# A change to a kernel

A Trainium2 kernel in raw Bass. Each change is traced through the code before it is run; then its result is given, and at the end why.

## The inputs

From the reference program:

~~~python
kernel_name = 'mk_flamingo_gated_d2_seqx_r8_4a60b0'
~~~

The reference program's inputs, by name, type and shape:

~~~text
x: float32 [32, 56, 256]
ctx_1024: float32 [32, 1500, 128]
mask_BxS2_bf1: bool [32, 1500]
g_xattn: float32 [2]
g_ffn: float32 [2]
L0_xattn_Wq: float32 [256, 256]
L0_xattn_bq: float32 [256]
L0_xattn_Wk: float32 [128, 256]
L0_xattn_bk: float32 [256]
L0_xattn_Wv: float32 [128, 256]
L0_xattn_bv: float32 [256]
L0_xattn_Wkv_dca: float32 [128, 512]
L0_xattn_bkv_dca: float32 [512]
L0_xattn_qn_w: float32 [16]
L0_xattn_qn_b: float32 [16]
L0_xattn_kn_w: float32 [16]
L0_xattn_kn_b: float32 [16]
L0_xattn_kn_dca_w: float32 [16]
L0_xattn_kn_dca_b: float32 [16]
L0_xattn_Wo: float32 [256, 256]
L0_xattn_bo: float32 [256]
L0_ffn_w_gate: float32 [704, 256]
L0_ffn_w_up: float32 [704, 256]
L0_ffn_w_down: float32 [256, 704]
L0_ffn_up_reorder_index: int32 [256]
L0_ffn_down_reorder_index: int32 [704]
L1_xattn_Wq: float32 [256, 2048]
L1_xattn_Wk: float32 [128, 1024]
L1_xattn_Wv: float32 [128, 1024]
L1_xattn_Wo: float32 [2048, 256]
L1_ffn_w_gate: float32 [256, 8]
L1_ffn_w1: float32 [8, 256, 1024]
L1_ffn_w2: float32 [8, 1024, 256]
~~~

## The kernel

This version passes the check below. Parts that the changes do not touch are left out, as marked.

~~~python
from contextlib import ExitStack
import math
import concourse.bass as bass
from concourse import mybir
from concourse.alu_op_type import AluOpType as ALU
ACT = mybir.ActivationFunctionType
AX = mybir.AxisListType
F32 = mybir.dt.float32
BF16 = mybir.dt.bfloat16
F16 = mybir.dt.float16
U32 = mybir.dt.uint32
I32 = mybir.dt.int32
U8 = mybir.dt.uint8
P = 128
BATCH, SEQ, D = 32, 56, 256
KEYS, DC = 1500, 128
PAIRS = BATCH // 2
TT = 2 * SEQ
NT = PAIRS
TOK = BATCH * SEQ
DK = D // P
# ... lines 22 to 30 left out
DCA = 16
# ... lines 32 to 38 left out
UP = 16.0
# ... lines 40 to 46 left out
        self.base = {"pro": 0, "first": len(prologue)}
# ... lines 48 to 60 left out
        self.start, at = {}, {"n": 0, **{r: 0 for r in free}}
# ... lines 62 to 76 left out
    def bank(self, part, key):
        return self.place(part, key) % 3
# ... lines 79 to 104 left out
def at_least(eng, sem, value):
    if isinstance(value, int) and value <= 0:
        return
    eng.wait_ge(sem, value)
def wait_alone(k, eng, sem, value):
    eng.wait_ge(sem, value).then_inc(k.waits_passed, 1)
class Chain:
    def __init__(self, eng, k):
        self.eng, self.k = eng, k
    def mark(self, ins):
        ins.then_inc(self.k.vec, 1)
        self.k.vec_marks += 1
        return self.k.vec_marks
    def settle(self):
        self.eng.wait_ge(self.k.vec, self.k.vec_marks)
class Kit:
# ... lines 121 to 126 left out
    def sems(self, *names):
        return [self.sem(n) for n in names]
    def sbuf(self, stack, name, shape, dt=F32):
        return stack.enter_context(self.nc.sbuf_tensor(name, shape, dt))
    def bank(self, n, rows, cols, at=0):
        lo = n * BANK + at
        return self.psum[rows[0]:rows[1], lo:lo + cols]
    def banks(self, n, count, rows, cols):
        return self.psum[rows[0]:rows[1], n * BANK:(n + count) * BANK].rearrange(
            "p (b c) -> p b c", c=BANK)[:, :, 0:cols]
def make_persistent(k):
    k.psum = k.keep.enter_context(k.nc.psum_tensor("psum", [P, 8 * BANK], F32))
    sb = lambda name, shape, dt=F32: k.sbuf(k.keep, name, shape, dt)
# ... lines 140 to 143 left out
    k.ones_row = sb("ones_row", [1, P])
# ... lines 145 to 157 left out
    k.norm = Norm(k)
    k.waits_passed = k.sem("waits_passed")
    with ExitStack() as s:
        k.normed = k.sbuf(s, "normed", [TT, NT, D])
# ... lines 162 to 183 left out
        self.turned, self.copied_a, self.copied_v = k.sems("turned", "copied_a", "copied_v")
    def start_turn(self, tiles_counted=False):
        self.base = self.runs * (NT // 4)
# ... lines 187 to 219 left out
class Norm(Turner):
# ... lines 221 to 232 left out
    def wait_tiles(self, eng, count):
        eng.wait_ge(self.tile, NT * (self.norms - 1) + count)
# ... lines 235 to 246 left out
    def rows(self, v, chain):
# ... lines 248 to 268 left out
    sb = lambda name, shape, dt=F32: k.sbuf(s, name, shape, dt)
# ... lines 270 to 322 left out
def setup(k):
    nc, i = k.nc, k.i
    norm = k.norm.start()
    (ld_x, ld_small, ld_w, consts, pool_own, w_ready, pe_small, small_ready, q_full, q_cen, q_log,
     q_rstd, q_var, q_hat, q_done, gates_rd, tails, q_read) = k.sems(
# ... lines 328 to 330 left out
    k.q_stacked, k.rows_loaded = k.sems("q_stacked", "a0_loaded")
    GROUP = 4 * TT
    with nc.Block() as block:
        @block.sync
        def _(sp):
# ... lines 336 to 338 left out
            sp.dma_start(k.wq[:, :, :], i["L0_xattn_Wq"].rearrange("(c p) n -> p c n", p=P)).then_inc(ld_w, 16)
            sp.dma_start(k.wk[:, :], i["L0_xattn_Wk"]).then_inc(ld_w, 16)
            sp.dma_start(k.wkv_d[:, :], i["L0_xattn_Wkv_dca"]).then_inc(ld_w, 16)
            sp.dma_start(k.wv[:, :], i["L0_xattn_Wv"]).then_inc(ld_w, 16)
            sp.dma_start(k.wo0[:, :, :], i["L0_xattn_Wo"].rearrange("(c p) n -> p c n", p=P)).then_inc(ld_w, 16)
            for m in range(HPAIRS):
                sp.dma_start(k.wo_par[HD0 * m:HD0 * (m + 1), :, :], i["L0_xattn_Wo"][
                    2 * HD0 * m:2 * HD0 * (m + 1), :].rearrange("(e d) n -> d e n", d=HD0)).then_inc(ld_w, 16)
# ... lines 347 to 351 left out
            for h in range(2):
# ... lines 353 to 356 left out
                for p in range(4):
                    for part, src in enumerate((k.q_hi, k.q_hi, k.q_lo)):
                        sp.dma_start(k.q_stack[32 * part:32 * part + 32, 4 * h + p, :],
                                     src[32 * p:32 * p + 32, h, :]).then_inc(k.q_stacked, 16)
            sp.wait_ge(tails, 32)
        @block.gpsimd
        def _(g):
# ... lines 364 to 368 left out
            g.affine_select(out=k.ident[:, :], in_=k.ident[:, :], compare_op=ALU.not_equal, fill=1.0,
                            base=0, pattern=[[-1, P]], channel_multiplier=1).then_inc(pool_own, 1)
            heads = k.same_head[:, :].rearrange("p (e d) -> p e d", d=HD0)
            blocks = ((heads, HD0, [[-HD0, 8], [0, HD0]]), (k.row_parity3[:, :, :], HD0, [[-2 * HD0, 3], [-HD0, 2]]))
            for ap, _height, first in blocks:
                g.affine_select(out=ap, in_=ap, compare_op=ALU.is_ge, fill=0.0, base=0, pattern=first,
                                channel_multiplier=1).then_inc(pool_own, 1)
            rep = k.rep16[:, :].rearrange("p (e d) -> p e d", d=HD0)
            g.affine_select(out=rep, in_=rep, compare_op=ALU.not_equal, fill=1.0, base=0,
                            pattern=[[0, 8], [-1, HD0]], channel_multiplier=1).then_inc(pool_own, 1)
# ... lines 379 to 384 left out
            g.memset(k.ones_row[:, :], 1.0).then_inc(pool_own, 1)
# ... lines 386 to 391 left out
            rows = lambda v: v.rearrange("(c p) -> p c", p=P)
            g.dma_start(k.bias_in[:, 0:2], rows(i["L0_xattn_bq"]), allow_slow_non_contiguous=True).then_inc(ld_small, 16)
            g.dma_start(k.bias_in[:, 2:4], rows(i["L0_xattn_bk"]), allow_slow_non_contiguous=True).then_inc(ld_small, 16)
            g.dma_start(k.bias_in[:, 4:6], rows(i["L0_xattn_bkv_dca"][0:D]), allow_slow_non_contiguous=True).then_inc(ld_small, 16)
            g.dma_start(k.bv_in[:, 0:2], rows(i["L0_xattn_bv"]), allow_slow_non_contiguous=True).then_inc(ld_small, 16)
            g.dma_start(k.bv_in[:, 2:4], rows(i["L0_xattn_bkv_dca"][D:2 * D]), allow_slow_non_contiguous=True).then_inc(ld_small, 16)
# ... lines 398 to 411 left out
        def _(v):
# ... lines 413 to 415 left out
            v.wait_ge(ld_w, 16 * (5 + HPAIRS))
# ... lines 417 to 423 left out
            for w, n in groups:
                w3 = w.rearrange("p (h d) -> p h d", d=HD0)
                v.tensor_tensor(w3, w3, k.wmean[:, n, :].unsqueeze(2).to_broadcast([P, HEADS, HD0]),
                                ALU.subtract).then_inc(w_ready, 1)
# ... lines 428 to 444 left out
            for n in range(8):
# ... lines 446 to 451 left out
                v.tensor_scalar(k.q_all[:, h, g * GROUP:(g + 1) * GROUP], k.qhat[:, n % 2, :],
                                k.lnwb[:, 0:1], k.lnwb[:, 1:2], ALU.mult, ALU.add).then_inc(q_done, 1)
# ... lines 454 to 457 left out
                v.tensor_tensor(k.q_lo[part], k.q_all[part], k.q_hi[part], ALU.subtract).then_inc(q_read, 1)
# ... lines 459 to 463 left out
        def _(pe):
# ... lines 465 to 470 left out
            pe.wait_ge(ld_w, 16 * (5 + HPAIRS))
# ... lines 472 to 477 left out
            norm.wait_all(pe)
# ... lines 479 to 498 left out
        def _(a):
# ... lines 500 to 506 left out
            for n in range(9):
                if n < 8:
# ... lines 509 to 513 left out
                    src = k.bank(n % 2, (0, P), GROUP)
# ... lines 515 to 558 left out
def slot0(part, odd, j, side):
    pieces = [(piece.split(".")[0], int(piece.split(".")[1])) for piece in SLOTS0[j][side]]
# ... lines 561 to 575 left out
def layer0_attention(k):
    nc, i = k.nc, k.i
    (full, free_a, free_v, m_full, m_free, s_full, shift_done, exp_done, pv_done, rstd, khat, hi_done, lo_done,
     q_forms, dup_rows, row_ready, o_read, rs_own, att_ready, resid_done, consts) = k.sems(
# ... lines 580 to 588 left out
    stacked = k.sems("a0_stacked0", "a0_stacked1")
# ... lines 590 to 606 left out
    with nc.Block() as block:
# ... lines 608 to 759 left out
        def read_values(copy, name, b, nxt, at):
            if name == "WD":
                dst, src = k.values_d[nxt][:, :], k.bank(at, (0, DCA), D)
# ... lines 763 to 765 left out
            dst, src = k.values[nxt][:, j:j + 2, :], k.bank(at, (0, CH0), 2 * D)
# ... lines 767 to 769 left out
        def _(a):
            def piece(part, pair, odd, name, b, batch):
# ... lines 772 to 777 left out
                elif name[0] == "K":
                    h = int(name[1])
                    for lo, hi, dca in spans(b):
                        c = 4 if dca else 2
                        a.activation(k.kc[:, h, b, lo:hi], k.bank(at, (0, P), hi - lo, lo), ACT.Identity,
                                     scale=k.lnwb[:, c:c + 1], bias=k.bias_w[:, c + h:c + h + 1])
# ... lines 784 to 792 left out
                elif name == "SD":
                    last = a.activation(k.probs_d[:, b, :], k.bank(at, (0, DCA), HALF), ACT.Exp,
                                        scale=SCALE0 / (UP * UP))
# ... lines 796 to 800 left out
            def inverse_root(read):
                wait_alone(k, a, free_a, read)
                a.activation(k.krs[:, :, :], k.krs[:, :, :], ACT.Exp, scale=-0.5).then_inc(rstd, 1)
# ... lines 804 to 807 left out
            def body(part, pair):
                for odd in range(2):
                    batch = 2 * pair + odd
                    for j in range(CHUNKS):
# ... lines 812 to 815 left out
                        a.activation(k.probs[j % 2][0:CH0, :, :], scores_bank((0, CH0)), ACT.Exp,
                                     scale=SCALE0 / (UP * UP)).then_inc(exp_done, 1)
# ... lines 818 to 835 left out
        def _(v):
# ... lines 837 to 863 left out
            def piece(part, pair, odd, name, b, batch):
# ... lines 865 to 889 left out
                else:
# ... lines 891 to 894 left out
                    v.scalar_tensor_tensor(out=row, in0=k.ytmp[:, :], scalar=k.gates[0:TT, 0:1],
                                           in1=row, op0=ALU.mult, op1=ALU.add).then_inc(resid_done, 1)
# ... lines 897 to 922 left out
        def _(g):
# ... lines 924 to 935 left out
            def diagonal(nb, nxt):
                g.tensor_tensor(
                    k.q_diag[nxt][0:PARTS, :, :, :],
                    k.q_stack[:, :, bass.ds(nb * SEQ, SEQ)].unsqueeze(2).to_broadcast([PARTS, HPAIRS, 2, SEQ]),
                    k.row_parity[:, :].unsqueeze(1).unsqueeze(3).to_broadcast([PARTS, HPAIRS, 2, SEQ]),
                    ALU.mult).then_inc(q_forms, 1)
            def blocks(nb):
                g.tensor_tensor(
                    k.q_block[:, :, :, :],
                    k.q_hi[:, :, bass.ds(nb * SEQ, SEQ)].unsqueeze(2).to_broadcast([P, 2, 8, SEQ]),
                    k.same_head[:, 0:P:HD0].unsqueeze(1).unsqueeze(3).to_broadcast([P, 2, 8, SEQ]),
# ... lines 947 to 971 left out
            clear_duplicates(0, ring.was_read("pro", 0, (1, "WD", 0)))
            pair_loop(g, body, UNROLL0)
HD1 = 128
KV = 8
QK_UP = 64.0
INNER = 704
IC = 6
ITAIL = INNER - 5 * P
IPAD = IC * P
IHALF = INNER // 2
FP8_MAX = 448.0
EXP_BITS = 0x7F800000
FP8_LEAST = 2.0 ** -6
FP8_MAGIC = 1.5 * 2.0 ** 20
def layer1_weights(k, s):
    k.qk_hi, k.qk_lo = (k.sbuf(s, n, [P, DK, HEADS, DC], F16) for n in ("qk_hi", "qk_lo"))
# ... lines 988 to 1001 stand in the diff
    k.up_mask = sb("up_mask", [P, D])
    k.down_mask = sb("down_mask", [P, IPAD])
    k.amax_w = sb("amax_w", [P, 2 * IC + DK])
    k.inv_w = sb("inv_w", [P, 2 * IC + DK])
    k.gate_scale = sb("gate_scale", [TT, IPAD])
    k.up_scale = sb("up_scale", [TT, IPAD])
    k.down_scale = sb("down_scale", [TT, D])
    k.qg_t = sb("qg_t", [P, DK, INNER], BF16)
    k.qu_t = sb("qu_t", [P, DK, INNER], BF16)
    k.qd_t = sb("qd_t", [P, IC, D], BF16)
    k.amax_x = sb("amax_x", [TT, NT])
    k.inv_x = sb("inv_x", [TT, NT])
    k.scale_x = sb("scale_x", [TT, NT])
    k.amax_t = sb("amax_t", [TT, NT])
    k.inv_t = sb("inv_t", [TT, NT])
    k.scale_t = sb("scale_t", [TT, NT])
    with ExitStack() as prep:
        k.wg = k.sbuf(prep, "wg", [P, IC, D])
# ... lines 1020 to 1027 stand in the diff
        k.kv1_t = k.sbuf(prep, "kv1_t", [HD1, KV, 2, DC])
        k.wq1_t = k.sbuf(prep, "wq1_t", [HD1, 2, D])
        k.product_up = [k.sbuf(prep, f"product_up{n}", [P, DK * DC + D]) for n in range(2)]
        with ExitStack() as tokens:
            k.xs = k.sbuf(tokens, "xs", [TT, NT, D])
            k.xm = k.sbuf(tokens, "xm", [TT, NT, D])
            k.qx = k.sbuf(tokens, "qx", [TT, NT, D], BF16)
        with ExitStack() as weights:
            k.wq1 = k.sbuf(weights, "wq1", [P, DK, HEADS * HD1])
            k.wk1 = k.sbuf(weights, "wk1", [DC, KV, HD1])
            k.wv1 = k.sbuf(weights, "wv1", [DC, KV, HD1])
            k.wo1 = k.sbuf(weights, "wo1", [HD1, HEADS, D])
    k.gate = sb("gate", [TT, NT, INNER])
    k.hidden = sb("hidden", [TT, NT, INNER])
    k.q_hidden = sb("q_hidden", [TT, 2, IPAD], BF16)
    k.qh_t = sb("qh_t", [P, 2, IC, TT], BF16)
    k.down_tmp = sb("down_tmp", [TT, 2, D])
def round_fp8(v, chain, value, magic, out):
    chain.mark(v.tensor_scalar(magic.bitcast(U32), value.bitcast(U32), EXP_BITS, None, ALU.bitwise_and))
    chain.settle()
    chain.mark(v.tensor_scalar(magic, magic, FP8_LEAST, FP8_MAGIC, ALU.max, ALU.mult))
    chain.settle()
    chain.mark(v.tensor_tensor(value, value, magic, ALU.add))
    chain.settle()
    return v.tensor_tensor(out, value, magic, ALU.subtract)
# ... lines 1053 to 1064 stand in the diff
        return k.bank((2, 7)[m % 2], (0, P), BANK)
    def chunk(c):
        return P if c < IC - 1 else ITAIL
# ... lines 1068 to 1083 stand in the diff
            sp.dma_start(k.wo1[:, :, :], i["L1_xattn_Wo"].rearrange("(h p) n -> p h n", p=P)).then_inc(ld1, 16)
# ... lines 1085 to 1101 stand in the diff
                g.tensor_tensor(k.qk_lo[:, :, m, :], k.product_up[m % 2][:, 0:D].rearrange("p (c n) -> p c n", n=DC),
                                k.qk_hi[:, :, m, :], ALU.subtract).then_inc(qk_split, 1)
# ... lines 1104 to 1117 stand in the diff
                    for c in range(DK):
                        last = pe.transpose(turned_weights(h)[:, D + c * P:D + (c + 1) * P],
                                            k.wq1[:, c, h * P:(h + 1) * P], k.ident[:, :])
                    last.then_inc(w_turned, 1)
                if h >= 1:
                    m = h - 1
                    pe.wait_ge(w_copied, m + 1)
                    if m >= 2:
                        pe.wait_ge(w_read, 2 * (m - 1))
                    for c in range(DK):
                        pe.matmul(product(m)[:, c * P:(c + 1) * P], k.wq1_t[:, m % 2, c * P:(c + 1) * P],
                                  k.kv1_t[:, m // 2, 0, :], start=True, stop=True)
                    pe.matmul(product(m)[:, D:2 * D], k.kv1_t[:, m // 2, 1, :], k.wo1[:, m, :],
# ... lines 1131 to 1147 stand in the diff
                              start=True, stop=True).then_inc(counted, 1)
                    n += 1
            pe.wait_ge(w_read, 2 * HEADS)
            n = 0
            for src, outer, inner in ((k.qg, IC, DK), (k.qu, IC, DK), (k.qd, DK, IC)):
                pe.wait_ge(wq_done, (k.qg, k.qu, k.qd).index(src) + 1)
                for c in range(inner):
                    if n >= 2:
                        pe.wait_ge(turned_read, n - 1)
                    for o in range(outer):
                        rows = chunk(o) if outer == IC else P
                        last = pe.transpose(turn_bank(k, n)[:, o * P:o * P + rows],
                                            src[0:rows, o, c * P:(c + 1) * P], k.ident_bf[0:rows, 0:rows])
                    last.then_inc(turned, 1)
                    n += 1
# ... lines 1163 to 1170 stand in the diff
                    last.then_inc(turned, 1)
                    n += 1
        @block.scalar
        def _(a):
            def copy_turned(h):
                a.wait_ge(w_turned, h + 1)
                if h >= 2:
                    a.wait_ge(w_full, h - 1)
                if h % 2 == 0:
                    a.activation(k.kv1_t[:, h // 2, :, :].rearrange("p n d -> p (n d)"), turned_weights(h)[:, 0:D],
                                 ACT.Identity)
                a.activation(k.wq1_t[:, h % 2, :], turned_weights(h)[:, D:2 * D], ACT.Identity).then_inc(w_copied, 1)
            def copy_product(m):
                a.wait_ge(w_full, m + 1)
                qk = product(m)[:, 0:D].rearrange("p (c n) -> p c n", n=DC)
                if m >= 2:
                    a.wait_ge(qk_split, 2 * (m - 1))
                a.activation(k.qk_hi[:, :, m, :], qk, ACT.Identity, scale=QK_UP).then_inc(qk_copied, 1)
                a.activation(k.vo_hi[:, m, :], product(m)[:, D:2 * D], ACT.Identity, scale=QK_UP).then_inc(qk_copied, 1)
                a.activation(k.product_up[m % 2][:, :], product(m), ACT.Identity, scale=QK_UP).then_inc(qk_copied, 1)
                a.wait_ge(qk_copied, 3 * m + 3).then_inc(w_read, 2)
            for h in range(HEADS + 1):
                if h < HEADS:
                    copy_turned(h)
# ... lines 1195 to 1253 stand in the diff
                tmp = k.wtmp[:, 0:pieces * size].rearrange("p (c n) -> p c n", n=size)
                mb = mask[:, 0:size].unsqueeze(1).to_broadcast([P, pieces, size])
                at_least(v, wq_done, m)
                chain.mark(v.tensor_tensor(tmp, w[:, :, :], mb, ALU.mult))
                chain.settle()
                chain.mark(v.tensor_reduce(k.amax_w[:, at:at + pieces], tmp, AX.X, ALU.max,
                                           apply_absolute_value=True))
                chain.settle()
                chain.mark(v.reciprocal(k.inv_w[:, at:at + pieces], k.amax_w[:, at:at + pieces]))
                chain.mark(v.tensor_scalar(k.amax_w[:, at:at + pieces], k.amax_w[:, at:at + pieces],
                                           1.0 / FP8_MAX, None, ALU.mult))
                chain.settle()
                for c in range(pieces):
                    chain.mark(v.tensor_scalar(w[:, c, :], w[:, c, :], k.inv_w[:, at + c:at + c + 1],
                                               FP8_MAX, ALU.mult, ALU.mult))
# ... lines 1269 to 1274 stand in the diff
            spread_column("down_scale", k.amax_w[:, 2 * IC:], DK, k.down_scale, TT)
            chain.mark(v.tensor_scalar(k.down_scale[:, :], k.down_scale[:, :], k.gates[0:TT, 2:3], None,
                                       ALU.mult))
            norm.vector(v, chain)
            norm.wait_tiles(v, NT)
            m = 0
            for dst, counts, pieces, width in ((k.qg_t, k.up_count, DK, INNER), (k.qu_t, k.up_count, DK, INNER),
                                               (k.qd_t, k.down_count, IC, D)):
                for c in range(pieces):
                    v.wait_ge(turned, m + 1)
                    v.tensor_scalar(dst[:, c, :], turn_bank(k, m)[:, 0:width], counts[:, c:c + 1], None,
# ... lines 1286 to 1311 stand in the diff
def turn_bank(k, n):
    return k.bank(n % 2 + 6, (0, P), BANK).bitcast(BF16)
def ffn_run(k):
    nc = k.nc
    (g_full, u_full, g_read, u_read, silu_done, hid_done, amax_done, scaled, rounding, rounded, turned,
     turned_read, y_full, y_read, resid_done, consts) = k.sems(*("f1_" + n for n in (
         "g_full", "u_full", "g_read", "u_read", "silu_done", "hid_done", "amax_done", "scaled", "rounding",
         "rounded", "turned", "turned_read", "y_full", "y_read", "resid_done", "consts")))
    HALVES = NT // 2
    def gu_banks(which):
        return k.banks(2 * which, 2, (0, TT), IHALF)
    def halves(ap):
        return ap.rearrange("p (h n) -> p h n", n=IHALF)
    def tile(ap, t):
        return ap[:, bass.ds(t, 1), :].rearrange("p o n -> p (o n)")
    def turned_bank(par):
        return k.bank(4 + par, (0, P), BANK).bitcast(BF16)
    with nc.Block() as block:
        @block.tensor
        def _(pe):
            with pe.Fori(0, NT) as t:
                for which, w, read, full in ((0, k.qg_t, g_read, g_full), (1, k.qu_t, u_read, u_full)):
                    pe.wait_ge(read, t + 1)
                    for h in range(2):
                        for c in range(DK):
                            last = pe.matmul(gu_banks(which)[:, h, :], k.qx_t[:, c, bass.ds(t * TT, TT)],
                                             w[:, c, h * IHALF:(h + 1) * IHALF],
                                             start=(c == 0), stop=(c == DK - 1))
                    last.then_inc(full, 1)
            def turn(t, par):
                pe.wait_ge(rounded, t + 1)
                pe.wait_ge(turned_read, t + 1)
# ... lines 1344 to 1346 left out
                last.then_inc(turned, 1)
            def down(t, par):
                pe.wait_ge(turned_read, t + 3)
# ... lines 1350 to 1355 left out
            with pe.Fori(0, HALVES - 1) as u:
                for par in range(2):
                    turn(2 * u + par + 1, 1 - par)
                    down(2 * u + par, par)
# ... lines 1360 to 1363 left out
        def _(v):
# ... lines 1365 to 1376 left out
            def find_scales(q):
                ts = slice(4 * q, 4 * q + 4)
                v.wait_ge(hid_done, 4 * q + 4)
                chain.mark(v.tensor_reduce(k.amax_t[:, ts], k.hidden[:, ts, :], AX.X, ALU.max,
                                           apply_absolute_value=True))
                chain.settle()
                chain.mark(v.reciprocal(k.inv_t[:, ts], k.amax_t[:, ts]))
                chain.mark(v.tensor_scalar(k.scale_t[:, ts], k.amax_t[:, ts], 1.0 / FP8_MAX, None, ALU.mult))
                chain.settle()
                v.tensor_scalar(k.inv_t[:, ts], k.inv_t[:, ts], FP8_MAX, None, ALU.mult).then_inc(amax_done, 1)
            def round_tiles(q):
                ts = slice(4 * q, 4 * q + 4)
                v.wait_ge(scaled, 4 * q + 4)
                value, magic = k.hidden[:, ts, :], k.gate[:, ts, :]
# ... lines 1391 to 1395 left out
                v.tensor_tensor(value, value, magic, ALU.add).then_inc(rounding, 1)
# ... lines 1397 to 1417 left out
        def _(a):
            for _n in range(2):
                a.nop().then_inc(turned_read, 1)
# ... lines 1421 to 1424 left out
            def scale_tiles(q):
                a.wait_ge(amax_done, q + 1)
                for t in range(4 * q, 4 * q + 4):
                    a.activation(k.hidden[:, t, :], k.hidden[:, t, :], ACT.Identity,
                                 scale=k.inv_t[:, t:t + 1]).then_inc(scaled, 1)
            def copy_turned(q):
                with a.Fori(2 * q, 2 * q + 2) as u:
                    for par in range(2):
                        t = 2 * u + par
                        a.wait_ge(turned, t + 1)
                        a.wait_ge(y_read, t + 1)
                        a.activation(k.qh_t[:, par, :, :].rearrange("p c n -> p (c n)"),
                                     turned_bank(par)[:, 0:IC * TT], ACT.Identity).then_inc(turned_read, 1)
# ... lines 1438 to 1443 left out
        def _(g):
            g.memset(k.q_hidden[:, :, INNER:IPAD], 0.0).then_inc(consts, 1)
# ... lines 1446 to 1451 left out
            with g.Fori(0, NT // 4) as q:
                g.wait_ge(rounding, q + 1)
                for n in range(4):
                    t = 4 * q + n
                    g.wait_ge(turned_read, t + 1)
                    g.tensor_tensor(k.q_hidden[:, n % 2, 0:INNER], tile(k.hidden, t), tile(k.gate, t),
                                    ALU.subtract).then_inc(rounded, 1)
# ... lines 1459 to 1490 left out
    sb = lambda name, shape, dt=F32: k.sbuf(s, name, shape, dt)
# ... lines 1492 to 1523 left out
def layer1_attention(k):
    nc, i = k.nc, k.i
    norm = k.norm.start_rows()
# ... lines 1527 to 1529 left out
    (ld_m, own_p, mask_done, x_turned, x_hi_done, x_lo_done, q_full, stage_a, stage_v, bias_out) = k.sems(
        *("p1_" + n for n in ("ld_m", "own_p", "mask_done", "x_turned", "x_hi_done", "x_lo_done", "q_full",
                              "stage_a", "stage_v", "bias_out")))
    stored = k.sems("p1_stored0", "p1_stored1")
    GROUPS, GC = 4, 4 * TT
    FIRST_MAX, MAX_STEP, SHIFT_AT = 25, 4, 56
    turns = Turns(PREP1, order1("first"), order1("mid"), order1("last"), ["OT"])
    (full, free, row_ready, s_full, sub_done, p_done, hi_done, lo_done, pv_done, ctx_hi_done, rows_hi_done,
     split_done, o_copied, heads_done, rs_own, max_own, consts, y_full, bias_loaded, heads_hi_done) = k.sems(*("a1_" + n for n in (
# ... lines 1539 to 1541 left out
    loaded = k.sems("a1_loaded0", "a1_loaded1")
    q_loaded = k.sems("a1_q_loaded0", "a1_q_loaded1")
# ... lines 1544 to 1563 left out
    with nc.Block() as block:
        @block.sync
        def _(sp):
# ... lines 1567 to 1574 left out
            def load_bias(batch):
                sp.dma_start(k.bias_row[:, :, :].rearrange("p b c -> p (b c)"),
                             k.bias_dram[bass.ds(batch, 1), :].to_broadcast([P, KEYS])).then_inc(bias_loaded, 16)
# ... lines 1578 to 1611 left out
        def _(pe):
# ... lines 1613 to 1695 left out
            for t in range(NT):
                g = t // 4
                norm.wait_tiles(pe, t + 1)
# ... lines 1699 to 1728 left out
        def _(a):
# ... lines 1730 to 1732 left out
            def unit(part, pair, odd, name, number, batch):
# ... lines 1734 to 1738 left out
                elif name == "OT":
                    a.activation(k.heads_hi[:, :, 1 - odd, :],
                                 k.bank(SHARED, (0, P), HQ).rearrange("p (h q) -> p h q", q=SEQ),
                                 ACT.Identity, scale=QK_UP).then_inc(heads_hi_done, 1)
# ... lines 1743 to 1747 left out
            def body(part, pair):
                for odd in range(2):
                    batch = 2 * pair + odd
                    for j in range(CHUNKS):
                        n = CHUNKS * batch + j
                        if part == "first" and odd == 0 and j == 0:
                            a.wait_ge(own_p, 4)
                        a.wait_ge(sub_done, n + 1)
                        src = k.shifted[j % 2][:, :, :].rearrange("p h c -> p (h c)")
# ... lines 1757 to 1759 left out
                        a.activation(k.probs[j % 2][0:CH1, :, :].rearrange("p h c -> p (h c)"), src, ACT.Exp,
                                     bias=bias, scale=SCALE1 / (UP * UP)).then_inc(p_done, 1)
# ... lines 1762 to 1765 left out
                        a.activation(k.probs_hi[j % 3][:, :], src, ACT.Exp,
                                     bias=bias, scale=SCALE1 / (UP * UP)).then_inc(hi_done, 1)
# ... lines 1768 to 1780 left out
            for n in range(GROUPS * HEADS):
# ... lines 1782 to 1787 left out
                a.activation(hi, q, ACT.Identity, scale=1.0 / QK_UP).then_inc(stage_a, 1)
# ... lines 1789 to 1793 left out
        def _(v):
            def subtract(part, batch, odd, j):
# ... lines 1796 to 1830 left out
            def split_heads(batch, par):
                v.wait_ge(heads_hi_done, batch + 1)
                v.scalar_tensor_tensor(out=k.heads_lo[:, :, par, :],
                                       in0=k.bank(SHARED, (0, P), HQ).rearrange("p (h q) -> p h q", q=SEQ),
                                       scalar=QK_UP, in1=k.heads_hi[:, :, par, :],
                                       op0=ALU.mult, op1=ALU.subtract).then_inc(free, 1)
# ... lines 1837 to 1841 left out
            def unit(part, pair, odd, name, number, batch):
                if name == "T":
                    v.wait_ge(ctx_hi_done, batch + 2)
                    v.scalar_tensor_tensor(out=k.ctx_lo[1 - odd][:, :, :], in0=shared(3, (0, P), SPAN1),
                                           scalar=UP, in1=k.ctx_hi[1 - odd][:, :, :],
                                           op0=ALU.mult, op1=ALU.subtract).then_inc(free, 1)
                else:
# ... lines 1849 to 1856 left out
                    v.tensor_tensor_reduce(k.masked[:, :, :], shared(3, (0, P), SPAN1), k.bias_row[:, :, :],
                                           1.0, -3e38, ALU.add, ALU.max, k.max_f[:, m:m + 1]).then_inc(free, 1)
# ... lines 1859 to 1882 left out
            for g in range(GROUPS):
                for c in range(DK):
                    v.wait_ge(x_hi_done, DK * g + c + 1)
                    part = (slice(None), c, slice(g * GC, (g + 1) * GC))
                    v.scalar_tensor_tensor(out=k.x1_lo[part], in0=x_group(g, c), scalar=UP, in1=k.x1_hi[part],
                                           op0=ALU.mult, op1=ALU.subtract).then_inc(x_lo_done, 1)
# ... lines 1889 to 1906 left out
        def _(g):
# ... lines 1908 to 1912 left out
            g.tensor_copy(k.mask_row[:, :], k.mask_row8[:, :]).then_inc(own_p, 1)
            g.wait_ge(own_p, 1)
            g.tensor_scalar(k.mask_row[:, :], k.mask_row[:, :], -MASKED, MASKED, ALU.mult, ALU.add
                            ).then_inc(own_p, 1)
            g.wait_ge(own_p, 2)
            g.tensor_copy(k.bias_perm[:, :].rearrange("b (j p) -> b p j", j=CHUNKS),
                          k.mask_row[:, :].rearrange("b (p j) -> b p j", j=CHUNKS)).then_inc(mask_done, 1)
            g.tensor_scalar(k.mask_bias[:, :, :], k.mask_col8[:, :, :], -MASKED, MASKED, ALU.mult, ALU.add
                            ).then_inc(own_p, 1)
            g.wait_ge(own_p, 3)
            g.tensor_scalar(k.mask_bias[:, :, :], k.mask_bias[:, :, :], LOG_UP, None, ALU.add).then_inc(own_p, 1)
            def body(part, pair):
                for odd in range(2):
                    batch = 2 * pair + odd
                    for j in range(CHUNKS):
                        n = CHUNKS * batch + j
                        g.wait_ge(hi_done, n + 1)
                        g.tensor_tensor(k.probs_lo[j % 3][:, :],
                                        k.probs[j % 2][0:CH1, :, :].rearrange("p h c -> p (h c)"),
                                        k.probs_hi[j % 3][:, :], ALU.subtract).then_inc(lo_done, 1)
# ... lines 1933 to 1935 left out
CAP = TOK // EXPERTS
# ... lines 1937 to 1942 left out
    sb = lambda name, shape, dt=F32: k.sbuf(s, name, shape, dt)
# ... lines 1944 to 1972 left out
def weights_hi(k, a, e):
    par, to = e % 2, e % 3
    for w, hi, loaded in ((k.w1, k.w1_hi, k.w1_loaded), (k.w2, k.w2_hi, k.w2_loaded)):
        a.wait_ge(loaded[par], 16 * (e // 2 + 1))
        a.activation(hi[to][:, :, :], w[par][:, :, :], ACT.Identity, scale=W_UP).then_inc(k.w_hi_done, 1)
def weights_lo(k, v, e):
    par, to = e % 2, e % 3
    for n, (w, hi, lo) in enumerate(((k.w1, k.w1_hi, k.w1_lo), (k.w2, k.w2_hi, k.w2_lo))):
        v.wait_ge(k.w_hi_done, 2 * e + n + 1)
        v.scalar_tensor_tensor(out=lo[to][:, :, :], in0=w[par][:, :, :], scalar=W_UP, in1=hi[to][:, :, :],
                               op0=ALU.mult, op1=ALU.subtract).then_inc(k.w_lo_done, 1)
def moe_route(k):
    nc, i = k.nc, k.i
    norm = k.norm.start_rows()
    k.dispatch = nc.dram_tensor("dispatch_scratch", (SLOTS + TOK, ROW), F32, kind="Internal").ap()
    k.w1_loaded, k.w2_loaded = k.sems("m_w1_loaded0", "m_w1_loaded1"), k.sems("m_w2_loaded0", "m_w2_loaded1")
    k.rows_in = k.sems(*(f"m_rows_in{q}" for q in range(4)))
    k.out_kept, k.w_hi_done, k.w_lo_done = k.sems("m_out_kept", "m_w_hi_done", "m_w_lo_done")
    turned, copied, T0, C0 = norm.turned, norm.copied_a, NT // 4, NT // 4
    (consts, filled, wide_full, wide_read, logits_full, shifted, exp_done, chosen,
     counted, indices, scattered, casts) = k.sems(*("m0_" + n for n in (
         "consts", "filled", "wide_full", "wide_read", "logits_full", "shifted",
         "exp_done", "chosen", "counted", "indices", "scattered", "casts")))
    GROUPS, GC, HALF_T = NT // 4, 4 * TT, NT // 2
# ... lines 1997 to 2004 left out
    with nc.Block() as block:
# ... lines 2006 to 2038 left out
        def _(pe):
# ... lines 2040 to 2048 left out
            def wide(g):
# ... lines 2050 to 2064 left out
            def count(h):
# ... lines 2066 to 2171 left out
def moe_experts(k):
    nc = k.nc
    GROUPS, GC = NT // 4, 4 * TT
    turned, copied, T0, C0 = k.norm.turned, k.norm.copied_a, 2 * GROUPS, GROUPS + DK * GROUPS
# ... lines 2176 to 2182 left out
    with nc.Block() as block:
# ... lines 2184 to 2189 left out
        def _(g):
            rows = k.out.rearrange("b s d -> (b s) d")
            for t in range(NT):
                g.wait_ge(mixed, t + 1)
                g.indirect_dma_start(rows, bass.IndirectOffsetOnAxis(ap=k.slots[:, t, TOKEN_AT:ROW].bitcast(I32),
                                                                     axis=0),
# ... lines 2196 to 2199 left out
        def _(pe):
# ... lines 2201 to 2209 left out
            for e in range(EXPERTS):
                w, rows = e % 3, slice(e * CAP, (e + 1) * CAP)
# ... lines 2212 to 2363 left out
~~~

## The check

Each version is built for the chip and then run in the instruction-level simulator with its race detector on. The run must end, and the outputs must be finite and agree with the reference within bounds. A version can fail by a data race, a semaphore race, a deadlock, NaN or inf, wrong values, a read of memory that it has not written, or a refusal by the build. The simulator fills memory that was never written with NaN and refuses most reads of bytes that still belong to an earlier tile. The race detector takes semaphore waits and drains, with what follows from them, as order. Queue order serves between TensorE's matmuls and transposes, except in the row-tile case below; on another engine it does not order a compute instruction's write after an earlier compute instruction's read, whatever the distance. It also counts as data races, when nothing orders them, two engines on one PSUM bank and 32-partition quadrant, reads included; two matmuls from different row tiles of one tiling mode into one bank and quadrant; and two Pool instructions in which different Q7 cores both read or both write the same 16 partitions, the cores being counted from each operand's start partition. A wait on an engine's compute instruction covers its earlier compute instructions. Most reads of SBUF or PSUM bytes last written under another tensor's name are refused, padding included.

## Change 1, to the kernel above

~~~diff
--- before.py
+++ after.py
@@ -988,14 +988,11 @@
     k.vo_hi, k.vo_lo = (k.sbuf(s, n, [DC, HEADS, D], F16) for n in ("vo_hi", "vo_lo"))
 def ffn_memory(k, s):
     sb = lambda name, shape, dt=F32: k.sbuf(s, name, shape, dt)
-    k.up_row_i = sb("up_row_i", [1, D], I32)
-    k.down_row_i = sb("down_row_i", [1, INNER], I32)
-    k.up_row = sb("up_row", [1, D])
-    k.down_row = sb("down_row", [1, INNER])
-    k.down_col = sb("down_col", [P, IC], I32)
+    k.count_row = sb("count_row", [1, D + IPAD])
+    k.down_col = sb("down_col", [P, DK + IC], I32)
+    k.index_col = sb("index_col", [P, DK + IC])
+    k.ones_bf = sb("ones_bf", [P, P], BF16)
     k.ones = sb("ones", [P, P])
-    k.feature_i = sb("feature_i", [P, IC], I32)
-    k.feature = sb("feature", [P, IC])
     k.up_count = sb("up_count", [P, DK])
     k.down_count = sb("down_count", [P, IC])
     k.diag = sb("diag", [P, 2, P])
@@ -1020,8 +1017,9 @@
         k.wu = k.sbuf(prep, "wu", [P, IC, D])
         k.wd = k.sbuf(prep, "wd", [P, DK, INNER])
         k.wtmp = k.sbuf(prep, "wtmp", [P, IC * D])
-        k.equal = k.sbuf(prep, "equal", [P, INNER])
-        k.idx_b = k.sbuf(prep, "idx_b", [P, INNER])
+        k.feature_i = k.sbuf(prep, "feature_i", [P, INNER], I32)
+        k.feature = k.sbuf(prep, "feature", [P, INNER])
+        k.equal = k.sbuf(prep, "equal", [P, 2, INNER], BF16)
         k.qg = k.sbuf(prep, "qg", [P, IC, D], BF16)
         k.qu = k.sbuf(prep, "qu", [P, IC, D], BF16)
         k.qd = k.sbuf(prep, "qd", [P, DK, IPAD], BF16)
@@ -1053,12 +1051,13 @@
 def ffn_prepare(k):
     nc, i = k.nc, k.i
     norm = k.norm.start_rows()
-    (ld, gathered, consts, own_p, casts, counted, spread, wq_done, turned, turned_read, tok_read,
-     x_done, scales, ld_w) = k.sems(*("f0_" + n for n in (
-         "ld", "gathered", "consts", "own_p", "casts", "counted", "spread", "wq_done",
-         "turned", "turned_read", "tok_read", "x_done", "scales", "ld_w")))
+    (ld, gathered, consts, casts, counted, wq_done, turned, turned_read,
+     x_done, scales, x_masked, x_scale, x_scaled, x_magic) = k.sems(*("f0_" + n for n in (
+         "ld", "gathered", "consts", "casts", "counted", "wq_done",
+         "turned", "turned_read", "x_done", "scales", "x_masked", "x_scale", "x_scaled", "x_magic")))
     (ld1, w_turned, w_copied, w_full, w_read, qk_copied, qk_split) = k.sems(*("w1_" + n for n in (
         "ld", "turned", "copied", "full", "read", "qk_copied", "qk_split")))
+    COUNTS = DK + IC + 1
     def turned_weights(h):
         return k.bank(h % 2, (0, P), BANK)
     def product(m):
@@ -1068,16 +1067,15 @@
     with nc.Block() as block:
         @block.sync
         def _(sp):
-            one = lambda v: v.rearrange("(o d) -> o d", o=1)
             up, down = i["L0_ffn_up_reorder_index"], i["L0_ffn_down_reorder_index"]
-            sp.dma_start(k.down_col[:, 0:IC - 1], down[0:5 * P].rearrange("(c p) -> p c", p=P),
+            sp.dma_start(k.down_col[:, DK:DK + IC - 1], down[0:5 * P].rearrange("(c p) -> p c", p=P),
                          allow_slow_non_contiguous=True).then_inc(ld, 16)
-            sp.dma_start(k.down_col[0:ITAIL, IC - 1:IC], down[5 * P:INNER].rearrange("(p o) -> p o", o=1)
+            sp.dma_start(k.down_col[0:ITAIL, DK + IC - 1:DK + IC], down[5 * P:INNER].rearrange("(p o) -> p o", o=1)
                          ).then_inc(ld, 16)
-            sp.dma_start(k.up_row_i[:, :], one(up)).then_inc(ld, 16)
-            sp.dma_start(k.down_row_i[:, :], one(down)).then_inc(ld, 16)
+            sp.dma_start(k.down_col[:, 0:DK], up.rearrange("(c p) -> p c", p=P),
+                         allow_slow_non_contiguous=True).then_inc(ld, 16)
             sp.dma_start(k.wd[:, :, :], i["L0_ffn_w_down"].rearrange("(c p) n -> p c n", p=P)
-                         ).then_inc(ld_w, 16)
+                         ).then_inc(ld1, 16)
             sp.dma_start(k.wk1[:, :, :], i["L1_xattn_Wk"].rearrange("p (g d) -> p g d", d=HD1)).then_inc(ld1, 16)
             sp.dma_start(k.wv1[:, :, :], i["L1_xattn_Wv"].rearrange("p (g d) -> p g d", d=HD1)).then_inc(ld1, 16)
             sp.dma_start(k.wq1[:, :, :], i["L1_xattn_Wq"].rearrange("(c p) n -> p c n", p=P)).then_inc(ld1, 16)
@@ -1085,17 +1083,20 @@
         @block.gpsimd
         def _(g):
             g.memset(k.ones[:, :], 1.0).then_inc(consts, 1)
-            g.iota(k.feature_i[:, :], [[P, IC]], base=0, channel_multiplier=1).then_inc(consts, 1)
+            g.iota(k.feature_i[:, :], [[1, INNER]], base=0, channel_multiplier=0).then_inc(consts, 1)
+            g.memset(k.ones_bf[:, :], 1.0).then_inc(consts, 1)
+            g.memset(k.count_row[:, D + INNER:], 0.0).then_inc(consts, 1)
+            g.memset(k.down_mask[:, INNER:IPAD], 0.0).then_inc(consts, 1)
             for w in (k.wg, k.wu):
-                g.memset(w[:, IC - 1, :], 1.0).then_inc(own_p, 1)
+                g.memset(w[:, IC - 1, :], 1.0).then_inc(consts, 1)
             g.memset(k.qd[:, :, INNER:IPAD], 0.0).then_inc(consts, 1)
-            g.wait_ge(ld, 64)
-            g.wait_ge(own_p, 2)
+            g.wait_ge(ld, 48)
+            g.wait_ge(consts, 8)
             for w, name in ((k.wg, "L0_ffn_w_gate"), (k.wu, "L0_ffn_w_up")):
                 for c in range(IC):
                     n = chunk(c)
                     g.indirect_dma_start(w[0:n, c, :], None, i[name], bass.IndirectOffsetOnAxis(
-                        ap=k.down_col[0:n, c:c + 1], axis=0)).then_inc(gathered, 16)
+                        ap=k.down_col[0:n, DK + c:DK + c + 1], axis=0)).then_inc(gathered, 16)
             g.wait_ge(gathered, 16 * 2 * IC)
             for m in range(HEADS):
                 g.wait_ge(qk_copied, 3 * m + 3)
@@ -1104,14 +1105,21 @@
                 g.tensor_tensor(k.vo_lo[:, m, :], k.product_up[m % 2][:, D:2 * D], k.vo_hi[:, m, :], ALU.subtract
                                 ).then_inc(qk_split, 1)
             g.wait_ge(qk_split, 2 * HEADS)
+            for q in range(NT // 4):
+                ts = slice(4 * q, 4 * q + 4)
+                norm.wait_tiles(g, 4 * q + 4)
+                mb = k.up_mask[0:TT, :].unsqueeze(1).to_broadcast([TT, 4, D])
+                g.tensor_tensor(k.xm[:, ts, :], k.normed[:, ts, :], mb, ALU.mult).then_inc(x_masked, 1)
+            for q in range(NT // 4):
+                ts = slice(4 * q, 4 * q + 4)
+                g.wait_ge(x_magic, q + 1)
+                g.tensor_tensor(k.qx[:, ts, :], k.xs[:, ts, :], k.xm[:, ts, :], ALU.subtract).then_inc(x_done, 1)
         def weight_products(pe):
-            pe.wait_ge(ld1, 64)
+            pe.wait_ge(ld1, 80)
             for h in range(HEADS + 1):
                 if h < HEADS:
                     if h >= 2:
                         pe.wait_ge(w_copied, h - 1)
-                    else:
-                        pe.wait_ge(scales, 1)
                     if h % 2 == 0:
                         for n, w in enumerate((k.wk1, k.wv1)):
                             pe.transpose(turned_weights(h)[:, n * P:(n + 1) * P], w[:, h // 2, :], k.ident[:, :])
@@ -1131,17 +1139,31 @@
                               start=True, stop=True).then_inc(w_full, 1)
         @block.tensor
         def _(pe):
-            pe.wait_ge(casts, 3)
-            pe.matmul(k.bank(0, (0, P), D), k.ones_row[:, :], k.up_row[:, :], start=True, stop=True)
-            for h in range(2):
-                last = pe.matmul(k.bank(1 + h, (0, P), IHALF), k.ones_row[:, :],
-                                 k.down_row[:, h * IHALF:(h + 1) * IHALF], start=True, stop=True)
-            last.then_inc(spread, 1)
-            pe.wait_ge(consts, 3)
+            pe.wait_ge(consts, 8)
+            n = 0
+            for size, pieces, count_banks in ((D, DK, (3,)), (INNER, IC, (4, 5))):
+                wide = size // len(count_banks)
+                for c in range(pieces):
+                    rows = P if size == D else chunk(c)
+                    pe.wait_ge(casts, 2 + n + 1)
+                    for h, bank in enumerate(count_banks):
+                        last = pe.matmul(k.bank(bank, (0, P), wide), k.ones_bf[0:rows, :],
+                                         k.equal[0:rows, n % 2, h * wide:(h + 1) * wide],
+                                         start=(c == 0), stop=(c == pieces - 1))
+                    last.then_inc(counted, 1)
+                    n += 1
+            pe.wait_ge(casts, 2 + n + 2)
+            for c in range(DK):
+                pe.matmul(k.bank(6, (0, P), 1, c), k.count_row[:, c * P:(c + 1) * P], k.ones[0:1, 0:1],
+                          start=True, stop=True)
+            for c in range(IC):
+                last = pe.matmul(k.bank(6, (0, P), 1, DK + c),
+                                 k.count_row[:, D + c * P:D + (c + 1) * P], k.ones[0:1, 0:1],
+                                 start=True, stop=True)
+            last.then_inc(counted, 1)
+            weight_products(pe)
             n = 0
             for _name, count, _dst in spreads(k):
-                if _name == "gate_scale":
-                    weight_products(pe)
                 for c in range(count):
                     pe.wait_ge(scales, n + 1)
                     pe.matmul(spread_bank(k, _name, c), k.ones[:, :], k.diag[:, n % 2, :],
@@ -1163,8 +1185,7 @@
             for q in range(NT // 4):
                 pe.wait_ge(x_done, q + 1)
                 for c in range(DK):
-                    pe.wait_ge(turned_read, 2 * DK + IC)
-                    at_least(pe, tok_read, n - (2 * DK + IC) - 1)
+                    pe.wait_ge(turned_read, max(2 * DK + IC, n - 1))
                     for t in range(4):
                         last = pe.transpose(turn_bank(k, n)[:, t * TT:(t + 1) * TT],
                                             k.qx[:, 4 * q + t, c * P:(c + 1) * P], k.ident_bf[0:TT, 0:TT])
@@ -1195,59 +1216,63 @@
                 if h >= 1:
                     copy_product(h - 1)
             norm.scalar(a)
+            def scale_rows(q):
+                a.wait_ge(x_scale, q + 1)
+                for t in range(4 * q, 4 * q + 4):
+                    a.activation(k.xs[:, t, :], k.normed[:, t, :], ACT.Identity,
+                                 scale=k.inv_x[:, t:t + 1]).then_inc(x_scaled, 1)
             n = 2 * DK + IC
+            scale_rows(0)
             for q in range(NT // 4):
+                if q + 1 < NT // 4:
+                    scale_rows(q + 1)
                 for c in range(DK):
                     a.wait_ge(turned, n + 1)
                     a.activation(k.qx_t[:, c, q * 4 * TT:(q + 1) * 4 * TT], turn_bank(k, n)[:, 0:4 * TT],
-                                 ACT.Identity).then_inc(tok_read, 1)
+                                 ACT.Identity).then_inc(turned_read, 1)
                     n += 1
         @block.vector
         def _(v):
             chain = Chain(v, k)
-            v.wait_ge(ld, 64)
-            v.wait_ge(consts, 3)
-            v.tensor_copy(k.up_row[:, :], k.up_row_i[:, :]).then_inc(casts, 1)
-            v.tensor_copy(k.down_row[:, :], k.down_row_i[:, :]).then_inc(casts, 1)
+            v.wait_ge(consts, 8)
             v.tensor_copy(k.feature[:, :], k.feature_i[:, :]).then_inc(casts, 1)
-            v.wait_ge(casts, 3)
-            v.wait_ge(spread, 1)
-            for size, pieces, count in ((D, DK, k.up_count), (INNER, IC, k.down_count)):
-                if size == D:
-                    src = k.bank(0, (0, P), D)
-                    chain.mark(v.tensor_copy(k.idx_b[:, 0:D], src))
-                else:
-                    for h in range(2):
-                        chain.mark(v.tensor_copy(k.idx_b[:, h * IHALF:(h + 1) * IHALF],
-                                                 k.bank(1 + h, (0, P), IHALF)))
-                chain.settle()
+            v.wait_ge(ld, 48)
+            v.tensor_copy(k.index_col[:, :], k.down_col[:, :]).then_inc(casts, 1)
+            v.wait_ge(casts, 2)
+            n = 0
+            for size, pieces, at in ((D, DK, 0), (INNER, IC, DK)):
                 for c in range(pieces):
-                    chain.mark(v.tensor_scalar(k.equal[:, 0:size], k.idx_b[:, 0:size],
-                                               k.feature[:, c:c + 1], None, ALU.is_equal))
-                    chain.settle()
-                    chain.mark(v.tensor_reduce(count[:, c:c + 1], k.equal[:, 0:size], AX.X, ALU.add))
-                    chain.settle()
+                    rows = P if size == D else chunk(c)
+                    if n >= 2:
+                        v.wait_ge(counted, n - 1)
+                    v.tensor_scalar(k.equal[0:rows, n % 2, 0:size], k.feature[0:rows, 0:size],
+                                    k.index_col[0:rows, at + c:at + c + 1], None, ALU.is_equal).then_inc(casts, 1)
+                    n += 1
+            v.wait_ge(counted, DK)
+            chain.mark(v.tensor_scalar(k.up_mask[:, :], k.bank(3, (0, P), D), 1.0, None, ALU.min))
+            v.tensor_copy(k.count_row[:, 0:D], k.bank(3, (0, 1), D)).then_inc(casts, 1)
+            v.wait_ge(counted, DK + IC)
+            halves = k.banks(4, 2, (0, P), IHALF)
+            chain.mark(v.tensor_scalar(k.down_mask[:, 0:INNER].rearrange("p (h n) -> p h n", n=IHALF), halves,
+                                       1.0, None, ALU.min))
+            v.tensor_copy(k.count_row[:, D:D + INNER].rearrange("p (h n) -> p h n", n=IHALF),
+                          k.banks(4, 2, (0, 1), IHALF)).then_inc(casts, 1)
+            chain.settle()
             n = 0
             def spread_column(name, column, pieces, dst, rows):
                 nonlocal n
                 for c in range(pieces):
                     if n >= 2:
-                        v.wait_ge(counted, n - 1)
+                        v.wait_ge(counted, COUNTS + n - 1)
                     v.tensor_scalar(k.diag[:, n % 2, :], k.ident[:, :], column[:, c:c + 1], None,
                                     ALU.mult).then_inc(scales, 1)
                     n += 1
-                v.wait_ge(counted, n)
+                v.wait_ge(counted, COUNTS + n)
                 chain.mark(v.tensor_copy(dst[:, 0:pieces * P],
                                          spread_bank(k, name, 0, pieces * P)[0:rows, :]))
                 chain.settle()
-            spread_column("up_count", k.up_count, DK, k.up_mask, P)
-            chain.mark(v.tensor_scalar(k.up_mask[:, :], k.up_mask[:, :], 1.0, None, ALU.min))
-            chain.settle()
-            spread_column("down_count", k.down_count, IC, k.down_mask, P)
-            chain.mark(v.tensor_scalar(k.down_mask[:, :], k.down_mask[:, :], 1.0, None, ALU.min))
-            chain.settle()
             v.wait_ge(gathered, 16 * 2 * IC)
-            v.wait_ge(ld_w, 16)
+            v.wait_ge(ld1, 80)
             for m, (w, q, mask, pieces, size, at) in enumerate((
                     (k.wg, k.qg, k.up_mask, IC, D, 0), (k.wu, k.qu, k.up_mask, IC, D, IC),
                     (k.wd, k.qd, k.down_mask, DK, INNER, 2 * IC))):
@@ -1269,6 +1294,10 @@
                 chain.settle()
                 round_fp8(v, chain, w[:, :, :], tmp, q[:, :, 0:size]).then_inc(wq_done, 1)
             v.wait_ge(wq_done, 3)
+            v.wait_ge(counted, COUNTS)
+            chain.mark(v.tensor_copy(k.up_count[:, :], k.bank(6, (0, P), DK)))
+            chain.mark(v.tensor_copy(k.down_count[:, :], k.bank(6, (0, P), IC, DK)))
+            chain.settle()
             spread_column("gate_scale", k.amax_w[:, 0:IC], IC, k.gate_scale, TT)
             spread_column("up_scale", k.amax_w[:, IC:2 * IC], IC, k.up_scale, TT)
             chain.mark(v.tensor_tensor(k.up_scale[:, :], k.up_scale[:, :], k.down_mask[0:TT, :], ALU.mult))
@@ -1286,26 +1315,31 @@
                                     ALU.mult).then_inc(turned_read, 1)
                     m += 1
             v.wait_ge(w_full, HEADS)
-            for q in range(NT // 4):
+            def find_scales(q):
                 ts = slice(4 * q, 4 * q + 4)
-                mb = k.up_mask[0:TT, :].unsqueeze(1).to_broadcast([TT, 4, D])
-                chain.mark(v.tensor_tensor(k.xm[:, ts, :], k.normed[:, ts, :], mb, ALU.mult))
-                chain.settle()
+                v.wait_ge(x_masked, q + 1)
                 chain.mark(v.tensor_reduce(k.amax_x[:, ts], k.xm[:, ts, :], AX.X, ALU.max,
                                            apply_absolute_value=True))
                 chain.settle()
                 chain.mark(v.reciprocal(k.inv_x[:, ts], k.amax_x[:, ts]))
                 chain.mark(v.tensor_scalar(k.scale_x[:, ts], k.amax_x[:, ts], 1.0 / FP8_MAX, None, ALU.mult))
                 chain.settle()
-                for t in range(4 * q, 4 * q + 4):
-                    chain.mark(v.tensor_scalar(k.xs[:, t, :], k.normed[:, t, :], k.inv_x[:, t:t + 1], FP8_MAX,
-                                               ALU.mult, ALU.mult))
+                v.tensor_scalar(k.inv_x[:, ts], k.inv_x[:, ts], FP8_MAX, None, ALU.mult).then_inc(x_scale, 1)
+            find_scales(0)
+            for q in range(NT // 4):
+                if q + 1 < NT // 4:
+                    find_scales(q + 1)
+                ts = slice(4 * q, 4 * q + 4)
+                value, magic = k.xs[:, ts, :], k.xm[:, ts, :]
+                v.wait_ge(x_scaled, 4 * q + 4)
+                chain.mark(v.tensor_scalar(magic.bitcast(U32), value.bitcast(U32), EXP_BITS, None, ALU.bitwise_and))
                 chain.settle()
-                round_fp8(v, chain, k.xs[:, ts, :], k.xm[:, ts, :], k.qx[:, ts, :]).then_inc(x_done, 1)
+                chain.mark(v.tensor_scalar(magic, magic, FP8_LEAST, FP8_MAGIC, ALU.max, ALU.mult))
+                chain.settle()
+                v.tensor_tensor(value, value, magic, ALU.add).then_inc(x_magic, 1)
             v.wait_ge(x_done, 4)
 def spreads(k):
-    return (("up_count", DK, None), ("down_count", IC, None), ("gate_scale", IC, None),
-            ("up_scale", IC, None), ("down_scale", DK, None))
+    return (("gate_scale", IC, None), ("up_scale", IC, None), ("down_scale", DK, None))
 def spread_bank(k, name, c, cols=P):
     n = [s[0] for s in spreads(k)].index(name)
     return k.bank(3 + 2 * (n % 2), (0, P), cols, c * P)
~~~

### Trace

1. The diff in order.
 - Memory: `count_row` [1,1024], `down_col` [P,8] int32, `index_col` [P,8], `ones_bf`. The four index rows go away. `feature_i` and `feature` become [P,704], and `equal` becomes [P,2,704] BF16, in `prep`.
 - Semaphores: `own_p`, `spread`, `tok_read`, `ld_w` go. `x_masked`, `x_scale`, `x_scaled`, `x_magic` come. `COUNTS` = 2+6+1 = 9.
 - SP: tail indices to column 7, up indices to columns 0:2, `wd` counted on `ld1`.
 - Pool: iota along the row, three new memsets, waits at 48 and 8, offsets from `DK + c`, then masking into `xm` and the final subtract into `qx`.
 - PE: counts by matmul in banks 3, 4, 5; transposed counts in bank 6; `weight_products` next; token transposes wait on `turned_read`.
 - ACT: `scale_rows`, with `turned_read` in the token copies.
 - DVE: `feature`, `index_col`, `equal`, masks, `count_row`; counts read late from bank 6; token quantization split.
 - `spreads` keeps three entries.

2. Constants and loads. Pool increments `consts` by ones 1, iota 2, ones_bf 3, count_row 4, down_mask 5, wg 6, wu 7, qd 8, which matches every `wait_ge(consts, 8)`. `ld` receives three DMAs, so 48 is full. `ld1` receives wd, wk1, wv1, wq1, wo1, so 80 is full. Each wait is for the total, the only value at which all data has landed, as the Trainium skill's DMA page says of completion increments.

3. Who writes `down_col` before its first reads? It is [128,8]. Columns 2 to 6 come from `k.down_col[:, DK:DK + IC - 1]`, all 128 partitions. Columns 0 and 1 come from `k.down_col[:, 0:DK]`, all partitions. Column 7 comes from `k.down_col[0:ITAIL, DK + IC - 1:DK + IC]`, with ITAIL = 704 - 640 = 64: partitions 0 to 63 only. Pool's gather takes `[0:n, DK + c:...]` with n = `chunk(5)` = 64, so it stays inside.

4. Does any other reader go past partition 63? DVE runs `v.tensor_copy(k.index_col[:, :], k.down_col[:, :])`. This takes all 128 partitions and all 8 columns, so it reads column 7 of partitions 64 to 127. The Pool stream from `g.memset(k.ones...)` through the gathers is fully printed and has no memset of `down_col`. The SP stream is printed up to the wo1 load, with every `ld` increment accounted for. Nothing writes those 64 words under the name `down_col`.

5. Could the old kernel have read them too? Its DVE copied only `up_row_i`, `down_row_i` and `feature_i`, each fully written, and `down_col` served only as gather offsets of n rows. The full-height read is new. The values are not needed later, because `equal` uses `index_col[0:rows, ...]` with rows = 64 for the tail, so a numeric result would not suffer. The read itself still touches bytes either never written or last written under another tensor of an earlier phase, and the check refuses the latter.

6. Count matmuls. `casts` is feature 1, index_col 2, equal pieces 3 to 10, count_row 11 and 12. PE waits 3 for n = 0, 6 for n = 3, 10 for n = 7, then 12. DVE writes piece 2 after `counted` 1 and piece 7 after 6, so both `equal` slots are released. The tail uses K = 64 on `ones_bf[0:64]` and `equal[0:64]`, both starting at partition 0. Products are 0 or 1 in BF16, accumulated in fp32, hence exact.

7. PSUM. DVE reads bank 3 after `counted` 2, while PE is in banks 4 and 5; it reads those after 8. Bank 6 then receives eight one-column outputs, each with `start=True`. Does a later start destroy an earlier column? The Trainium skill's PSUM page says first_mm clears bits and not data, so the single-matmul results stay. `weight_products` uses banks 0, 1, 2, 7. The first spread, in banks 3 and 4, waits `scales` 1, issued after DVE's reads of counts are settled. `up_scale` reaches bank 6 only after that as well. No conflict is visible.

8. `count_row` is read up to 1024. Columns 0:256 and 256:960 come from DVE, and 960:1024 from the memset. `down_mask` 704:768 is a memset and 0:704 DVE. These two tails were handled, unlike that of `down_col`.

9. Spreads. The first wait by DVE after its first write is at n = 2 for `counted` 9+1 = 10, the first spread matmul, which frees `diag` slot 0. The last, n = 13, waits 21. These agree with PE's increments.

10. Tokens. `xm` shares space with `wq1` and its neighbours. Pool passes `qk_split` for all heads, which follows `w_full` for all, so PE's weight reads have ended. `xs` is written after `x_scale`, itself after DVE's `w_full` wait. For q = 0, `x_masked` 1, `x_scale` 1, `x_scaled` 4, `x_magic` 1, `x_done` 1; for q = 3, 4, 4, 16, 4, 4. No cycle arises, as Pool masks all four groups before waiting on `x_magic`.

11. `turned_read` now has two incrementers. Can ACT fill a count meant for DVE? ACT's first increment follows `turned` 11, which PE issues after `turned_read` 10, all DVE's. PE's waits for n = 10, 11, 12, 17 are 10, 10, 11, 16. Ordered.

12. Weighing: the counts, banks and handoffs close. The copy of `down_col` is met early in the phase on every schedule, and half of its last column has no writer. The forecast is a refusal for reading unwritten or stale bytes. What remains open is only whether another writer sits in unseen lines, which the printed streams make unlikely.

Verdict before the run: it reads memory that it has not written, or goes out of bounds (chance of passing: 6 in 100).

### Result

The version read memory that it had not written, or went out of bounds.

~~~text
RuntimeError: Attempt to read data for sbuf tensor down_col (id: 96) accessed memory that's potentially conflicting with
  - q_stack (line 130, 
~~~

## Trying a fix

Step 4 found it: the refused read of `down_col` is DVE's full-height copy into `index_col`, which includes unwritten column 7 of partitions 64 to 127. The `q_stack` in the message is the conflicting tensor, created at line 130; the text is cut there.

~~~diff
--- before.py
+++ after.py
@@ -1238,5 +1238,7 @@
             v.tensor_copy(k.feature[:, :], k.feature_i[:, :]).then_inc(casts, 1)
             v.wait_ge(ld, 48)
-            v.tensor_copy(k.index_col[:, :], k.down_col[:, :]).then_inc(casts, 1)
+            v.tensor_copy(k.index_col[:, 0:DK + IC - 1], k.down_col[:, 0:DK + IC - 1])
+            v.tensor_copy(k.index_col[0:ITAIL, DK + IC - 1:DK + IC],
+                          k.down_col[0:ITAIL, DK + IC - 1:DK + IC]).then_inc(casts, 1)
             v.wait_ge(casts, 2)
             n = 0
~~~

The two copies read exactly what the three index DMAs write, and the tail comparison uses only rows 0 to 63 of column 7. The second copy alone increments `casts`, so every later count stays, and a wait on it covers the first copy. The new risk is small; a second fault in the later token or PSUM handoffs, hidden until now, is the main doubt. Chance of passing: 83 in 100.

The patched version passed the check.

The pass confirms that the two copies read only loaded words, and that `casts` still works with one increment: the wait for 2 covers the first copy through the second. The patch cures the fault and adds no wait; it costs one more copy instruction and gives up nothing of the change. The patched version was not run on a chip.

## Why change 1 failed

The deciding rule is the check's: most reads of SBUF or PSUM bytes last written under another tensor's name are refused, whether or not the values are used later. Before the change `down_col` served only as gather offsets cut to `0:n`, so the short tail column was never read past its loaded rows.

On a chip the stray words would be harmless by the code: they are converted and stored in `index_col`, but the tail piece uses only `k.index_col[0:rows, ...]` with 64 rows, and the gather takes `0:n`. Only the checker objects; not run on a chip.

The trace in hindsight. The forecast was right. Steps 3 and 4 decided it, and they hold. Step 5 left open whether the bytes were unwritten or stale; the message names a potential conflict with an earlier tensor, which points to stale bytes. Together with the pass of the patch it also settles the doubt in step 12 about an unseen writer. Step 10 places `xm` wrongly, though this decided nothing. If the two stacks are filled from the same address, then with 16 heads `xs` and `wq1` each take 16 KiB of a partition, so `xs` lies on `wq1`, and `xm` on `wk1`, `wv1` and half of `wo1`. The waits that step 10 names order these writes too. The patched version keeps the counts of step 6, with `casts` ending at 12, and its pass shows no second fault behind the first.

To carry over. For every new or widened read, check that each word it takes, on every partition, has been written under that tensor's name, even if later instructions use only part of the result. A short tail column read at full height is one such case; either cut the read to the loaded rows or write the rest first. If a compute instruction's read is split into several on the same engine, keep its increment on the last piece or recount every wait on its semaphore.
